# A change to a kernel

A Trainium2 kernel in raw Bass. Each change is traced through the code before it is run; then its result is given, and at the end why.

## The inputs

From the reference program:

~~~python
kernel_name = 'mk_sandwich_d1_jaxref_r2_2a031b'
~~~

The reference program's inputs, by name, type and shape:

~~~text
L0_attn_x: float32 [4, 2048, 512]
L0_attn_Wq: float32 [512, 512]
L0_attn_bq: float32 [512]
L0_attn_Wk: float32 [512, 512]
L0_attn_bk: float32 [512]
L0_attn_Wv: float32 [512, 512]
L0_attn_bv: float32 [512]
L0_attn_Wo: float32 [512, 512]
L0_attn_bo: float32 [512]
L0_ffn_weight: float32 [512, 512]
L0_ffn_bias: float32 [512]
L0_ffn_so_conv_w: float32 [128, 4]
L0_ffn_so_conv_b: float32 [128]
L0_ffn_so_gamma: float32 [128]
L0_ffn_so_beta: float32 [128]
L0_ffn_so_lin_w: float32 [512, 128]
L0_ffn_so_lin_b: float32 [512]
L0_ffn_si_conv_w: float32 [128, 4]
L0_ffn_si_conv_b: float32 [128]
L0_ffn_si_gamma: float32 [128]
L0_ffn_si_beta: float32 [128]
L0_ffn_si_lin_w: float32 [512, 128]
L0_ffn_si_lin_b: float32 [512]
~~~

## The kernel

This version passes the check below. Parts that the changes do not touch are left out, as marked.

~~~python
from contextlib import ExitStack
import numpy as np
import concourse.bass as bass
from concourse import mybir
F32 = mybir.dt.float32
F16 = mybir.dt.float16
ALU = mybir.AluOpType
ACT = mybir.ActivationFunctionType
AX = mybir.AxisListType
P = 128
B, S, D = 4, 2048, 512
G = D // 4
C = D // P
TILES = S // P
GROUP = 4
GROUPS = TILES // GROUP
TOPK = 32
EPS = 1e-5
NEG = 10000.0
W_SCALE = 2.0 ** 8
A_SCALE = 2.0 ** 5
P_SCALE = 2.0 ** 13
QKV_DOWN = A_SCALE / (W_SCALE * W_SCALE)
S_SCALE = 1.0 / (A_SCALE * A_SCALE * float(np.sqrt(np.float32(D))))
V_DOWN = 1.0 / W_SCALE
O_GAIN = P_SCALE * A_SCALE
FF_SCALE = W_SCALE * W_SCALE
def chunks_of(t):
    return t // GROUP + 1
NG = B * GROUPS
TS = B * TILES
HALF = 8
HALVES = HALF * (NG + 1) + 4
VQK = ("v", "q", "k")
def chunks(T):
    return T % TILES // GROUP + 1
def chunk_at(T, j):
    return sum(chunks(u) for u in range(T)) + j
def width(T, j):
    return min(512, P * (T % TILES + 1) - 512 * j)
def vqk_at(kind, g, c):
    return 3 * C * g + C * VQK.index(kind) + c
def stages(H):
    g, h = divmod(H, HALF)
    kind, c = (VQK + ("vo",))[h // 2], 2 * (h % 2)
    return [(kind, g, c), (kind, g, c + 1)] if g < NG else []
def s_tile(H):
    g, h = divmod(H, HALF)
    if h == 7 and g < NG:
        return GROUP * g
    if h in (0, 2, 4) and 0 < g <= NG:
        return GROUP * (g - 1) + 1 + h // 2
    return None
def pv_tile(H):
    g, h = divmod(H, HALF)
    if h in (1, 3, 5, 6) and 0 < g <= NG:
        return GROUP * (g - 1) + (1, 3, 5, 6).index(h)
    return None
def due(H, lag):
    g, h = divmod(H - lag, HALF)
    if h in (2, 3, 5, 6) and 0 < g <= NG:
        return GROUP * (g - 1) + (2, 3, 5, 6).index(h)
    return None
def pe_items(H):
    attention = []
    if s_tile(H) is not None:
        attention = [("s", s_tile(H), j) for j in range(chunks(s_tile(H)))]
    if pv_tile(H) is not None:
        attention = [("pv", pv_tile(H), j) for j in range(chunks(pv_tile(H)))]
    items = stages(H) + attention if H % HALF < 2 else attention + stages(H)
    if due(H, 4) == 0:
        items.append(("x", 0))
    return items
class Count:
    def __init__(self, sem, step=1):
        self.sem, self.step = sem, step
    def at(self, i):
        return (i + 1) * self.step
def need(eng, signal, i):
    if i >= 0:
        eng.wait_ge(signal.sem, signal.at(i))
def layer_block(nc, x, wqkvo, bqkv, bo, ffw, ffb, linw, linb, convw, chan, ident, negid, mask, out):
    ctx = ExitStack()
    with ctx:
        def sem(name):
            return ctx.enter_context(nc.semaphore(name))
        def sig(name, step=1):
            return Count(sem(name), step)
        x1_d = nc.dram_tensor("x1_scratch", [TS, P, D], F32, kind="Internal").ap()
        h2_d = nc.dram_tensor("h2_scratch", [TS, P, D], F32, kind="Internal").ap()
        xc_d = nc.dram_tensor("xc_scratch", [TS, P, 2 * P], F32, kind="Internal").ap()
        x_t = x.rearrange("b (t p) d -> (b t) p d", p=P)
        psum = ctx.enter_context(nc.psum_tensor("psum", [P, 8, 512], F32))
        M_BANK = [psum[:, n, :] for n in range(6)]
        Y_BANK = [psum[:, n, :] for n in (6, 7)]
        def keep(name, shape, dt):
            return ctx.enter_context(nc.sbuf_tensor(name, shape, dt))
        idn = keep("idn", [P, P], F32)
        chan_s = keep("chan_s", [P, 2, 3], F32)
        csum = keep("csum", [P, 2, 2 * P], F32)
        dsq = keep("dsq", [P, 2, 2, 2 * P], F32)
        rowmean = keep("rowmean", [P, 1], F32)
        expo = keep("expo", [P, 8], F32)
        with ExitStack() as actx:
            def sa(name, shape, dt):
                return actx.enter_context(nc.sbuf_tensor(name, shape, dt))
            w_hi = sa("w_hi", [P, 4, C, D], F16)
            w_lo = sa("w_lo", [P, 4, C, D], F16)
            hT = sa("hT", [P, 2, 2, C, 512], F16)
            xg = sa("xg", [P, GROUP, D], F32)
            hhl = sa("hhl", [P, GROUP, 2, D], F16)
            raw = sa("raw", [P, 2, D], F32)
            vT = sa("vT", [P, 2, C, 512], F16)
            qT = sa("qT", [P, 2, 2, C, 512], F16)
            kT = sa("kT", [P, 2, C, S], F16)
            v = sa("v", [P, 2, TILES, D], F16)
            sS = sa("sS", [P, 2, S], F32)
            phl = sa("phl", [P, 4, 2, 512], F16)
            pT = sa("pT", [P, 4, 2, 512], F16)
            ob = sa("ob", [P, 2, D], F32)
            xr = sa("xr", [P, 4, D], F32)
            hb = sa("hb", [P, 2, D], F32)
            prod = sa("prod", [P, D], F32)
            avg = sa("avg", [P, P], F32)
            pilot = sa("pilot", [P, 2 * P], F32)
            bo_b = sa("bo_b", [P, D], F32)
            cw_b = sa("cw_b", [P, 2, D], F32)
            mask_s = sa("mask_s", [P, 512], F32)
            bqkv_s = sa("bqkv_s", [P, 3, C], F32)
            st1 = sa("st1", [P, GROUP, 6], F32)
            mv1 = sa("mv1", [P, 2, GROUP, 2], F32)
            ve1 = sa("ve1", [P, GROUP], F32)
            rs1 = sa("rs1", [P, 2, GROUP], F32)
            pm = sa("pm", [P, 3, 4], F32)
            nm = sa("nm", [P, 3], F32)
            ssum = sa("ssum", [P, 3], F32)
            rcp = sa("rcp", [P, 2], F32)
            st2 = sa("st2", [P, 6], F32)
            mv2 = sa("mv2", [P, 2, 2], F32)
            ve2 = sa("ve2", [P, 1], F32)
            rs2 = sa("rs2", [P, 2, 2], F32)
            st3 = sa("st3", [P, 6], F32)
            mv3 = sa("mv3", [P, 2, 2], F32)
            ve3 = sa("ve3", [P, 1], F32)
            rs3 = sa("rs3", [P, 2, 1], F32)
        with ExitStack() as bctx:
            def sc(name, shape, dt):
                return bctx.enter_context(nc.sbuf_tensor(name, shape, dt))
            fw = sc("fw", [P, 2, C, D], F16)
            lw = sc("lw", [P, 2, D], F32)
            lb = sc("lb", [2, 2, D], F16)
            lb_raw = sc("lb_raw", [2, 2, D], F32)
            lb_hi = sc("lb_hi", [2, 2, D], F16)
            ones = sc("ones", [2, P], F16)
            ffb_b = sc("ffb_b", [P, D], F32)
            nid = sc("nid", [P, P], F16)
            wstage = sc("wstage", [P, C, D], F32)
            xcg = sc("xcg", [P, 2, GROUP, 2, P], F32)
            h2 = sc("h2", [P, 4, D], F32)
            x1 = sc("x1", [P, 4, D], F32)
            bn_sq = sc("bn_sq", [P, 2], F32)
            bn_mean = sc("bn_mean", [P, 2], F32)
            bn_var = sc("bn_var", [P, 2], F32)
            bn_ve = sc("bn_ve", [P, 2], F32)
            bn_sc = sc("bn_sc", [P, 2], F32)
            bn_bi = sc("bn_bi", [P, 2], F32)
            warm = sc("warm", [P, 1], F32)
            xa = sc("xa", [P, 2, GROUP, 2, P], F32)
            h2T = sc("h2T", [P, 2, 2, C, P], F16)
            xsT = sc("xsT", [P, 2, 2, C, P], F16)
            ex = sc("ex", [P, 4, 2, D], F32)
            cut = sc("cut", [P, 2, 2, D], F32)
            rest = sc("rest", [P, 2, 2, D], F32)
            sel = sc("sel", [P, 2, 2, D], F32)
            xs = sc("xs", [P, 2, D], F32)
            zz = sc("zz", [P, 8, D], F32)
            t_in = sc("t_in", [P, 2, D], F32)
            zn = sc("zn", [P, 2, D], F32)
            junk = sc("junk", [P, D], F32)
            m8 = sc("m8", [P, 2, 8], F32)
            e8 = sc("e8", [P, 2, 8], F32)
            c8 = sc("c8", [P, 2, 3, 8], F32)
            nmx = sc("nmx", [P, 2], F32)
            den = sc("den", [P, 2, 2], F32)
            rden = sc("rden", [P, 4, 2], F32)
            zsum = sc("zsum", [P, 2], F32)
            zneg = sc("zneg", [P, 4], F32)
            zsq = sc("zsq", [P, 2], F32)
            zvar = sc("zvar", [P, 1], F32)
            zsc = sc("zsc", [P, 2, 2], F32)
        m_items = [i for H in range(HALVES) for i in pe_items(H) if i[0] != "pv"]
        m_place = {i: n for n, i in enumerate(m_items)}
        const_in, bias_in = sem("const_in"), sem("bias_in")
        w_in = [sem(f"w_in_{w}") for w in "qkvo"]
        setup_bias, setup_pool = sem("setup_bias"), sem("setup_pool")
        w_hi_ok, w_lo_ok = sig("w_hi_ok"), sig("w_lo_ok")
        xg_in = [sig(f"xg_in{j}", 16) for j in range(GROUP)]
        hT_in = [sig(f"hT_in{j}", 32) for j in range(GROUP)]
        pT_in = [sig(f"pT_in{j}", 32) for j in range(4)]
        xr_in = [sig(f"xr_in{j}", 16) for j in range(4)]
        x1_out = [sig(f"x1_out{j}", 16) for j in range(4)]
        h2_out = [sig(f"h2_out{j}", 16) for j in range(2)]
        xc_out = [sig(f"xc_out{j}", 16) for j in range(2)]
        ln_stat = sig("ln_stat")
        ln_mv = sig("ln_mv")
        ln_ve = sig("ln_ve")
        ln_rs = sig("ln_rs")
        hn_ok = sig("hn_ok")
        h_hi = sig("h_hi")
        h_lo = sig("h_lo")
        vqk_ps = sig("vqk_ps")
        vqk_ev = sig("vqk_ev")
        vqk_lo = sig("vqk_lo")
        vo_ps = sig("vo_ps")
        vo_hi = sig("vo_hi")
        vo_lo = sig("vo_lo")
        s_ps = sig("s_ps")
        s_ev = sig("s_ev")
        nm_ok = sig("nm_ok")
        p_ok = sig("p_ok")
        p_hi = sig("p_hi")
        p_lo = sig("p_lo")
        pv_ps = sig("pv_ps")
        rcp_ok = sig("rcp_ok")
        o_ev = sig("o_ev")
        relu_ok = sig("relu_ok")
        st2_ok = sig("st2_ok")
        mv2_ok = sig("mv2_ok")
        ve2_ok = sig("ve2_ok")
        rsd2_ok = sig("rsd2_ok")
        rs2_ok = sig("rs2_ok")
        n_ok = sig("n_ok")
        x1_ok = sig("x1_ok")
        st3_ok = sig("st3_ok")
        mv3_ok = sig("mv3_ok")
        ve3_ok = sig("ve3_ok")
        rs3_ok = sig("rs3_ok")
        h2_ok = sig("h2_ok")
        pr_ok = sig("pr_ok")
        xc_ok = sig("xc_ok")
        x_ps = sig("x_ps")
        x_ev = sig("x_ev")
        dev_ok = sig("dev_ok")
        dsq_ok = sig("dsq_ok")
        csum_ok = sig("csum_ok")
        sums_ps = sem("sums_ps")
        dev_last, sq_last = sig("dev_last"), sig("sq_last")
        def deviation_of(T):
            return (dev_ok, T) if T < TS - 2 else (dev_last, T - TS + 2)
        def m_bank(item):
            return M_BANK[m_place[item] % 6]
        def m_freed(item):
            kind, *rest = item
            if kind in VQK:
                return vqk_ev, vqk_at(kind, *rest)
            if kind == "vo":
                return vo_lo, GROUP * rest[0] + rest[1]
            if kind == "s":
                return s_ev, chunk_at(*rest)
            return x_ev, rest[0]
        def ln_call(g, j):
            return j if g == 0 else GROUP - 1 + g
        passed = sem("passed")
        def wait_apart(eng, signal, value):
            eng.wait_ge(signal.sem, value)
            eng.sem_inc(passed, 1)
        w_stage = v[:].rearrange("p h t n -> p (h t n)").bitcast(F32).rearrange("p (w c n) -> p w c n", w=4, c=C)
        W_ORDER = (2, 0, 1, 3)
        LAG_IN, LAG_Z, LAG_STAT, LAG_NORM, LAG_OUT = 2, 3, 4, 5, 6
        TOP_STEPS = 2 * (2 * (TOPK // 8) - 1)
        lin_in, ffw_in = sem("lin_in"), sem("ffw_in")
        lb_ok, fw_hi = sem("lb_ok"), sem("fw_hi")
        lin_lo, fw_lo = sem("lin_lo"), sem("fw_lo")
        bn_stat, bn_ok_b = sem("bn_stat"), sem("bn_ok_b")
        xc_in = [sig(f"xc_in{n}", 16) for n in range(2)]
        h2_in = [sig(f"h2_in{n}", 16) for n in range(4)]
        x1_in = [sig(f"x1_in{n}", 16) for n in range(4)]
        out_st = [sig(f"out_st{n}", 16) for n in range(2)]
        gelu_ok = sig("gelu_ok")
        lg_ps = sig("lg_ps")
        mx_ok = sig("mx_ok")
        nmx_ok = sig("nmx_ok")
        e8_ok = sig("e8_ok")
        ex_ok = sig("ex_ok")
        top_ok = sig("top_ok")
        rden_ok = sig("rden_ok")
        sel_ok = sig("sel_ok")
        xs_ok = sig("xs_ok")
        hT_ps = sig("hT_ps")
        hT_hi = sig("hT_hi")
        hm_ps = sig("hm_ps")
        hT_lo = sig("hT_lo")
        xT_ps = sig("xT_ps")
        xT_hi = sig("xT_hi")
        xm_ps = sig("xm_ps")
        xT_lo = sig("xT_lo")
        full_ps = sig("full_ps")
        tf_ok = sig("tf_ok")
        t1_ok = sig("t1_ok")
        in_ps = sig("in_ps")
        tin_ok = sig("tin_ok")
        z0_ok = sig("z0_ok")
        z_ok = sig("z_ok")
        zsum_ok = sig("zsum_ok")
        zneg_ok = sig("zneg_ok")
        zsq_ok = sig("zsq_ok")
        zvar_ok = sig("zvar_ok")
        zrs_ok = sig("zrs_ok")
        zsc_ok = sig("zsc_ok")
        zn_ok = sig("zn_ok")
        out_ok = sig("out_ok")
        L_BANK = [psum[:, n, :] for n in (0, 1)]
        HT_BANK, XT_BANK = psum[:, 2, :], psum[:, 3, :]
        F_BANK, I_BANK = psum[:, 4, :], psum[:, 5, :]
        X_BANKS = psum[:, 6:8, :].rearrange("p b (t r n) -> p (b t) r n", t=2, r=2)
        S_BANK = psum[:, 5, :]
        ct_ps = sig("ct_ps")
        OUT, IN = 0, 1
        PREP = HALF * NG
        def gelu_at(n):
            return 0 if n == 0 else n // GROUP + 1
        def live(i, lag):
            return 0 <= i - lag < TS
        with nc.Block() as block:
            @block.sync
            def _(sp):
                def load_x(g, j):
                    need(sp, h_lo, GROUP * (g - 1) + j)
                    sp.dma_start(xg[:, j, :], x_t[GROUP * g + j]).then_inc(xg_in[j].sem, 16)
                def transpose_h(g, j):
                    need(sp, vqk_ps, vqk_at("k", g - 2, C - 1))
                    sp.wait_ge(h_lo.sem, h_lo.at(GROUP * g + j))
                    for a in range(2):
                        sp.dma_start_transpose(hT[:, g % 2, a, :, P * j:P * (j + 1)], hhl[:, j, a, :]).then_inc(hT_in[j].sem, 16)
                def transpose_p(T):
                    for j in range(chunks(T)):
                        n, w = chunk_at(T, j), width(T, j)
                        need(sp, pv_ps, n - 4)
                        sp.wait_ge(p_lo.sem, p_lo.at(n))
                        for a in range(2):
                            sp.dma_start_transpose(pT[:, n % 4, a, 0:w].rearrange("p (c n) -> p c n", n=P), phl[:, n % 4, a, 0:w]) \
                                .then_inc(pT_in[n % 4].sem, 16)
                def load_residual(T):
                    need(sp, x1_out[T % 4], T // 4 - 1)
                    need(sp, h2_ok, T - 4)
                    sp.dma_start(xr[:, T % 4, :], x_t[T]).then_inc(xr_in[T % 4].sem, 16)
                def store_x1(T):
                    sp.wait_ge(x1_ok.sem, x1_ok.at(T))
                    sp.dma_start(x1_d[T], xr[:, T % 4, :]).then_inc(x1_out[T % 4].sem, 16)
                def store_h2(T):
                    sp.wait_ge(h2_ok.sem, h2_ok.at(T))
                    sp.dma_start(h2_d[T], hb[:, T % 2, :]).then_inc(h2_out[T % 2].sem, 16)
                def store_xc(T):
                    signal, i = deviation_of(T)
                    sp.wait_ge(signal.sem, signal.at(i))
                    sp.dma_start(xc_d[T], dsq[:, T % 2, 0, :]).then_inc(xc_out[T % 2].sem, 16)
                def rows_of(H):
                    for lag, move in ((-1, load_residual), (2, store_x1), (4, store_h2), (5, store_xc)):
                        if due(H, lag) is not None:
                            move(due(H, lag))
                def load_conv(k):
                    need(sp, ct_ps, k - 2)
                    for n in range(2):
                        sp.wait_ge(xc_out[n].sem, xc_out[n].at((GROUP * k + 2 + n) // 2))
                    sp.dma_start(xcg[:, k % 2].rearrange("p t r n -> p t (r n)"),
                                 xc_d[GROUP * k:GROUP * (k + 1)].rearrange("t p n -> p t n")).then_inc(xc_in[k % 2].sem, 16)
                def load_h2(n):
                    need(sp, xs_ok, n - 4)
                    need(sp, hT_ps, n - 4)
                    sp.wait_ge(h2_out[n % 2].sem, h2_out[n % 2].at(n // 2))
                    sp.dma_start(h2[:, n % 4, :], h2_d[n]).then_inc(h2_in[n % 4].sem, 16)
                def load_x1(n):
                    need(sp, out_ok, n - 4)
                    sp.wait_ge(x1_out[n % 4].sem, x1_out[n % 4].at(n // 4))
                    sp.dma_start(x1[:, n % 4, :], x1_d[n]).then_inc(x1_in[n % 4].sem, 16)
                def store(n):
                    sp.wait_ge(out_ok.sem, out_ok.at(n))
                    sp.dma_start(out[n], zn[:, n % 2, :]).then_inc(out_st[n % 2].sem, 16)
# ... lines 379 to 383 left out
                for j in range(GROUP):
                    transpose_h(0, j)
                for dst, src in ((bo_b[:], bo), (mask_s[:], mask), (idn[:], ident), (chan_s[:], chan), (cw_b[:], convw)):
                    sp.dma_start(dst, src).then_inc(const_in, 16)
                for j in range(GROUP):
# ... lines 389 to 433 left out
            def _(pe):
                def three(outp, n, total, stat, mov):
                    for k, (a, c) in enumerate(((0, 0), (0, 1), (1, 0))):
                        mm = nc.tensor.matmul(outp, stat(a), mov(c), start=(n == 0 and k == 0),
                                              stop=(n == total - 1 and k == 2))
                    return mm
                def take_m(item):
                    n = m_place[item]
                    if n >= 6:
                        signal, i = m_freed(m_items[n - 6])
                        pe.wait_ge(signal.sem, signal.at(i))
                    return m_bank(item)
                def project(kind, g, c):
# ... lines 447 to 453 left out
                    for n in range(C):
                        mm = three(bank, n, C, lambda a: (w_hi, w_lo)[a][:, w, n, P * c:P * (c + 1)], lambda a: h[:, a, n, :])
                    mm.then_inc(vqk_ps.sem, 1)
                def values(g, j):
                    bank = take_m(("vo", g, j))
                    if j == 0:
                        pe.wait_ge(vqk_lo.sem, vqk_lo.at(vqk_at("v", g, C - 1)))
                        if g == 0:
                            pe.wait_ge(w_lo_ok.sem, w_lo_ok.at(3))
                    for n in range(C):
                        mm = three(bank, n, C, lambda a: vT[:, a, n, P * j:P * (j + 1)], lambda a: (w_hi, w_lo)[a][:, 3, n, :])
                    mm.then_inc(vo_ps.sem, 1)
                def scores(T, j):
                    bank, w = take_m(("s", T, j)), width(T, j)
                    if j == 0:
                        pe.wait_ge(vqk_lo.sem, vqk_lo.at(vqk_at("k", T // GROUP, C - 1)))
                    q = qT[:, T // GROUP % 2]
                    for n in range(C):
                        mm = three(bank[:, 0:w], n, C, lambda a: q[:, a, n, P * (T % GROUP):P * (T % GROUP + 1)],
                                   lambda a: kT[:, a, n, 512 * j:512 * j + w])
                    mm.then_inc(s_ps.sem, 1)
                def product(T, j):
                    n, t = chunk_at(T, j), T % TILES
                    if j == 0:
                        pe.wait_ge(vo_lo.sem, vo_lo.at(T))
                        need(pe, o_ev, T - 2)
                    pe.wait_ge(pT_in[n % 4].sem, pT_in[n % 4].at(n // 4))
                    for k in range(width(T, j) // P):
                        mm = three(Y_BANK[T % 2], GROUP * j + k, t + 1, lambda a: pT[:, n % 4, a, P * k:P * (k + 1)],
                                   lambda a: v[:, a, GROUP * j + k, :])
                    mm.then_inc(pv_ps.sem, 1)
                def pilot_mean(T):
                    bank = take_m(("x", T))
                    pe.wait_ge(xc_ok.sem, xc_ok.at(2 * T + 1))
                    pe.wait_ge(setup_pool, 3)
                    nc.tensor.matmul(bank[:, 0:2 * P], avg[:], dsq[:, T % 2, 0, :], start=True, stop=True).then_inc(x_ps.sem, 1)
# ... lines 490 to 502 left out
                def conv_columns(k):
                    pe.wait_ge(xc_in[k % 2].sem, xc_in[k % 2].at(k // 2))
                    need(pe, gelu_ok, -1 if k < 1 else gelu_at(GROUP * (k - 1) + 3))
                    for j in range(GROUP):
                        for s in range(2):
                            mm = nc.tensor.matmul(X_BANKS[:, j, s, :], xcg[:, k % 2, j, s, :], idn[:], is_transpose=True,
                                                  start=(j % 2 == 0 and s == 0), stop=(j % 2 == 1 and s == 1), skip_group_check=True)
                    mm.then_inc(ct_ps.sem, 1)
                def channel_sums():
                    def add(src, m, s, first, last):
                        return nc.tensor.matmul(S_BANK[:, 2 * m + s:2 * m + s + 1], src[:, m, P * s:P * (s + 1)], rowmean[:],
                                                start=first, stop=last, skip_group_check=True)
                    pe.wait_ge(vo_lo.sem, vo_lo.at(TS - 1))
                    pe.wait_ge(s_ev.sem, s_ev.at(chunk_at(TS, 0) - 1))
                    pe.wait_ge(csum_ok.sem, csum_ok.at(TS - 3))
                    for m in range(2):
                        for s in range(2):
                            add(csum, m, s, m + s == 0, False)
                    for T in (TS - 2, TS - 1):
                        for m, ready in ((0, dev_last), (1, sq_last)):
                            pe.wait_ge(ready.sem, ready.at(T - TS + 2))
                            for s in range(2):
                                mm = add(dsq[:, T % 2], m, s, False, T == TS - 1 and m + s == 2)
                    mm.then_inc(sums_ps, 1)
                pe.wait_ge(lin_in, 16 * 3)
                pe.wait_ge(lin_lo, 1)
# ... lines 529 to 531 left out
                def logits(n):
                    slot, j = (n // GROUP) % 2, n % GROUP
                    pe.wait_ge(gelu_ok.sem, gelu_ok.at(gelu_at(n)))
                    for s in range(2):
                        need(pe, ex_ok, 2 * n - 2 + s)
                        nc.tensor.matmul(L_BANK[s], ones[:], lb[:, s, :], start=True, stop=False)
                        nc.tensor.matmul(L_BANK[s], xa[:, slot, j, s, :], lw[:, s, :], start=False, stop=True).then_inc(lg_ps.sem, 1)
                def transposed(src, bank, signal):
                    for c in range(C):
                        mm = nc.tensor.matmul(bank[:, P * c:P * (c + 1)], src[:, P * c:P * (c + 1)], idn[:],
                                              is_transpose=True, start=(c == 0), stop=(c == C - 1), skip_group_check=True)
                    mm.then_inc(signal.sem, 1)
                def less_hi(bank, hi, signal):
                    nc.tensor.matmul(bank, nid[:], hi.rearrange("p c n -> p (c n)"), start=False, stop=True,
                                     skip_group_check=True).then_inc(signal.sem, 1)
                def expand(bank, pair, signal):
                    for c in range(C):
                        mm = three(bank, c, C, lambda a: pair[:, a, c, :], lambda a: fw[:, a, c, :])
                    mm.then_inc(signal.sem, 1)
                logits(0)
# ... lines 552 to 582 left out
            def _(act):
                def weight_hi(n):
                    w = W_ORDER[n]
                    act.wait_ge(w_in[w], 16)
                    nc.scalar.activation(w_hi[:, w], w_stage[:, w], ACT.Copy, scale=W_SCALE).then_inc(w_hi_ok.sem, 1)
                def hi_h(g, j):
                    act.wait_ge(hn_ok.sem, hn_ok.at(GROUP * g + j))
                    need(act, hT_in[j], g - 1)
                    nc.scalar.activation(hhl[:, j, 0, :], xg[:, j, :], ACT.Copy).then_inc(h_hi.sem, 1)
# ... lines 592 to 601 left out
                def hi_vo(g, j):
                    T = GROUP * g + j
                    act.wait_ge(vo_ps.sem, vo_ps.at(T))
                    nc.scalar.activation(v[:, 0, T % TILES, :], m_bank(("vo", g, j)), ACT.Copy, scale=V_DOWN).then_inc(vo_hi.sem, 1)
                def exponential(T):
                    w = P * (T % TILES + 1)
                    act.wait_ge(nm_ok.sem, nm_ok.at(T))
                    nc.scalar.activation(sS[:, T % 2, 0:w], sS[:, T % 2, 0:w], ACT.Exp, bias=nm[:, T % 3:T % 3 + 1],
                                         accum_out=ssum[:, T % 3:T % 3 + 1]).then_inc(p_ok.sem, 1)
                def hi_p(T, part):
                    for j in range(chunks(T))[part]:
                        n, w = chunk_at(T, j), width(T, j)
                        act.wait_ge(p_ok.sem, p_ok.at(T))
                        need(act, pT_in[n % 4], n // 4 - 1)
                        nc.scalar.activation(phl[:, n % 4, 0, 0:w], sS[:, T % 2, 512 * j:512 * j + w], ACT.Copy, scale=P_SCALE) \
                            .then_inc(p_hi.sem, 1)
                def relu_o(T):
                    act.wait_ge(o_ev.sem, o_ev.at(T))
                    nc.scalar.activation(ob[:, T % 2, :], ob[:, T % 2, :], ACT.Relu).then_inc(relu_ok.sem, 1)
                def normed(T):
                    act.wait_ge(rs2_ok.sem, rs2_ok.at(T))
                    nc.scalar.activation(ob[:, T % 2, :], ob[:, T % 2, :], ACT.Identity, bias=rs2[:, T % 2, 1:2],
                                         scale=rs2[:, T % 2, 0:1]).then_inc(n_ok.sem, 1)
                def pilot_out(T):
                    act.wait_ge(x_ps.sem, x_ps.at(T))
                    nc.scalar.activation(pilot[:], m_bank(("x", T))[:, 0:2 * P], ACT.Copy).then_inc(x_ev.sem, 1)
# ... lines 628 to 688 left out
                def gelu(k, j0, j1):
                    slot = k % 2
                    act.wait_ge(ct_ps.sem, ct_ps.at(k))
                    need(act, lg_ps, 2 * GROUP * (k - 1) - 1)
                    for s in range(2):
                        i = nc.scalar.activation(xa[:, slot, j0:j1, s, :], X_BANKS[:, j0:j1, s, :], ACT.Gelu, bias=bn_bi[:, s:s + 1],
                                                 scale=bn_sc[:, s:s + 1])
                    i.then_inc(gelu_ok.sem, 1)
# ... lines 697 to 709 left out
                def half(k, before, bank, dst, after):
                    act.wait_ge(before.sem, before.at(k))
                    nc.scalar.activation(dst, bank.rearrange("p (c n) -> p c n", c=C), ACT.Copy, scale=W_SCALE) \
                        .then_inc(after.sem, 1)
# ... lines 714 to 762 left out
            def _(dve):
                def weight_lo(n):
                    w = W_ORDER[n]
                    dve.wait_ge(w_hi_ok.sem, w_hi_ok.at(n))
                    nc.vector.scalar_tensor_tensor(w_lo[:, w], w_stage[:, w], W_SCALE, w_hi[:, w], ALU.mult, ALU.subtract) \
                        .then_inc(w_lo_ok.sem, 1)
                def ln_stats(g, j):
                    dve.wait_ge(xg_in[j].sem, xg_in[j].at(g))
                    nc.vector.bn_stats(st1[:, j, :], xg[:, j, :]).then_inc(ln_stat.sem, 1)
                    wait_apart(dve, ln_stat, ln_stat.at(GROUP * g + j))
                    nc.vector.bn_aggr(mv1[:, g % 2, j, :], st1[:, j, :]).then_inc(ln_mv.sem, 1)
                def ln_norm(g, j):
                    dve.wait_ge(ln_rs.sem, ln_rs.at(ln_call(g, j)))
                    nc.vector.tensor_scalar(xg[:, j, :], xg[:, j, :], mv1[:, g % 2, j, 0:1], rs1[:, g % 2, j:j + 1],
                                            ALU.subtract, ALU.mult).then_inc(hn_ok.sem, 1)
                def lo_vqk(kind, g, c):
                    n = vqk_at(kind, g, c)
                    dst = {"v": vT[:, :, c, :], "q": qT[:, g % 2, :, c, :],
                           "k": kT[:, :, c, 512 * (g % GROUPS):512 * (g % GROUPS + 1)]}[kind]
                    dve.wait_ge(vqk_ev.sem, vqk_ev.at(n))
                    nc.vector.tensor_tensor(dst[:, 1], raw[:, n % 2, :], dst[:, 0], ALU.subtract).then_inc(vqk_lo.sem, 1)
                def lo_vo(g, j):
                    T = GROUP * g + j
                    dve.wait_ge(vo_hi.sem, vo_hi.at(T))
                    nc.vector.scalar_tensor_tensor(v[:, 1, T % TILES, :], m_bank(("vo", g, j)), V_DOWN, v[:, 0, T % TILES, :],
                                                   ALU.mult, ALU.subtract).then_inc(vo_lo.sem, 1)
                def score_rows(T):
                    last = chunks(T) - 1
                    for j in range(chunks(T)):
# ... lines 792 to 796 left out
                        if j < last:
                            nc.vector.tensor_scalar(dst, src, S_SCALE, None, ALU.mult, ALU.max,
                                                    accum_out=pm[:, T % 3, j:j + 1]).then_inc(s_ev.sem, 1)
                        else:
                            nc.vector.tensor_tensor_reduce(out=dst, in0=src, in1=mask_s[:, 512 - w:512], scale=S_SCALE,
                                                           scalar=-3e38, op0=ALU.add, op1=ALU.max,
                                                           accum_out=pm[:, T % 3, j:j + 1]).then_inc(s_ev.sem, 1)
                    dve.wait_ge(s_ev.sem, s_ev.at(chunk_at(T, last)))
                    nc.vector.tensor_reduce(nm[:, T % 3:T % 3 + 1], pm[:, T % 3, 0:last + 1], AX.X, ALU.max,
                                            negate=True).then_inc(nm_ok.sem, 1)
                def lo_p(T, part):
                    for j in range(chunks(T))[part]:
                        n, w = chunk_at(T, j), width(T, j)
                        dve.wait_ge(p_hi.sem, p_hi.at(n))
                        nc.vector.scalar_tensor_tensor(phl[:, n % 4, 1, 0:w], sS[:, T % 2, 512 * j:512 * j + w], P_SCALE,
                                                       phl[:, n % 4, 0, 0:w], ALU.mult, ALU.subtract).then_inc(p_lo.sem, 1)
                def bias_o(T):
                    dve.wait_ge(p_ok.sem, p_ok.at(T))
                    nc.vector.reciprocal(rcp[:, T % 2:T % 2 + 1], ssum[:, T % 3:T % 3 + 1]).then_inc(rcp_ok.sem, 1)
                    dve.wait_ge(pv_ps.sem, pv_ps.at(chunk_at(T + 1, 0) - 1))
                    dve.wait_ge(rcp_ok.sem, rcp_ok.at(T))
                    need(dve, x1_ok, T - 2)
                    nc.vector.scalar_tensor_tensor(ob[:, T % 2, :], Y_BANK[T % 2], rcp[:, T % 2:T % 2 + 1], bo_b[:], ALU.mult, ALU.add) \
                        .then_inc(o_ev.sem, 1)
                def attention_stats(T):
                    dve.wait_ge(relu_ok.sem, relu_ok.at(T))
                    nc.vector.bn_stats(st2[:], ob[:, T % 2, :]).then_inc(st2_ok.sem, 1)
                    wait_apart(dve, st2_ok, st2_ok.at(T))
                    nc.vector.bn_aggr(mv2[:, T % 2, :], st2[:]).then_inc(mv2_ok.sem, 1)
                def residual_stats(T):
                    dve.wait_ge(x1_ok.sem, x1_ok.at(T))
                    nc.vector.bn_stats(st3[:], xr[:, T % 4, :]).then_inc(st3_ok.sem, 1)
                    wait_apart(dve, st3_ok, st3_ok.at(T))
                    nc.vector.bn_aggr(mv3[:, T % 2, :], st3[:]).then_inc(mv3_ok.sem, 1)
                def convolution(T):
# ... lines 832 to 834 left out
                    nc.vector.tensor_scalar(hb[:, T % 2, :], xr[:, T % 4, :], mv3[:, T % 2, 0:1], rs3[:, T % 2, 0:1],
                                            ALU.subtract, ALU.mult).then_inc(h2_ok.sem, 1)
                    for r in range(2):
                        dve.wait_ge(h2_ok.sem, h2_ok.at(T))
                        need(dve, xc_ok, 2 * T + r - 1)
                        nc.vector.tensor_tensor(prod[:], hb[:, T % 2, :], cw_b[:, r, :], ALU.mult).then_inc(pr_ok.sem, 1)
                        dve.wait_ge(pr_ok.sem, pr_ok.at(2 * T + r))
                        need(dve, xc_out[T % 2], T // 2 - 1)
                        need(dve, csum_ok, T - 2)
                        nc.vector.tensor_reduce(dsq[:, T % 2, 0, P * r:P * (r + 1)], prod[:].rearrange("p (g f) -> p g f", f=4),
                                                AX.X, ALU.add).then_inc(xc_ok.sem, 1)
                    if T >= TS - 2:
                        deviations(T)
                def deviations(T):
                    dve.wait_ge(xc_ok.sem, xc_ok.at(2 * T + 1))
                    nc.vector.tensor_tensor(dsq[:, T % 2, 0, :], dsq[:, T % 2, 0, :], pilot[:], ALU.subtract).then_inc(dev_last.sem, 1)
                    dve.wait_ge(dev_last.sem, dev_last.at(T - TS + 2))
                    nc.vector.tensor_tensor(dsq[:, T % 2, 1, :], dsq[:, T % 2, 0, :], dsq[:, T % 2, 0, :], ALU.mult) \
                        .then_inc(sq_last.sem, 1)
                def late(H, *steps):
                    for lag, step in steps:
                        if due(H, lag) is not None:
                            step(due(H, lag))
# ... lines 858 to 861 left out
                dve.wait_ge(bias_in, 16)
                nc.vector.tensor_scalar(bqkv_s[:], bqkv_s[:], A_SCALE, None, ALU.mult).then_inc(setup_bias, 1)
                for n in range(4):
                    weight_lo(n)
                dve.wait_ge(const_in, 16 * 5)
                nc.vector.tensor_scalar(bo_b[:], bo_b[:], O_GAIN, None, ALU.mult).then_inc(setup_bias, 1)
                dve.wait_ge(setup_bias, 2)
                ln_stats(1, 0)
                ln_stats(1, 1)
                first, rest_of = slice(0, 2), slice(2, 4)
                for H in range(HALVES):
                    g, h = divmod(H, HALF)
                    s, st = s_tile(H), stages(H)
                    if h == 0:
                        if st:
                            lo_vqk(*st[0])
                        late(H, (2, residual_stats))
                        if st:
                            lo_vqk(*st[1])
                        if s is not None:
                            score_rows(s)
                        late(H, (3, convolution))
                    elif h == 1:
                        early = s_tile(H - 1)
                        for n, part in ((0, first), (1, rest_of)):
                            if st:
                                lo_vqk(*st[n])
                            if early is not None:
                                lo_p(early, part)
                        late(H, (3, convolution))
                        if g + 1 < NG:
                            ln_stats(g + 1, 2)
                            ln_stats(g + 1, 3)
                    elif h == 2:
                        if s is not None:
                            score_rows(s)
                        if st:
                            lo_vqk(*st[0])
                        late(H, (0, bias_o))
                        if s is not None:
                            lo_p(s, first)
                        if st:
                            lo_vqk(*st[1])
                        if s is not None:
                            lo_p(s, rest_of)
                        if g + 1 < NG:
                            for j in range(GROUP):
                                ln_norm(g + 1, j)
                    elif h == 4:
                        if s is not None:
                            score_rows(s)
                        if st:
                            lo_vqk(*st[0])
                        late(H, (1, attention_stats))
                        if s is not None:
                            lo_p(s, first)
                        if st:
                            lo_vqk(*st[1])
                        if s is not None:
                            lo_p(s, rest_of)
                        late(H, (2, residual_stats))
                    elif h == 7:
                        if s is not None:
                            score_rows(s)
                        if st:
                            lo_vo(*st[0][1:])
                        late(H, (1, attention_stats))
                        if s is not None:
                            lo_p(s, first)
                        if st:
                            lo_vo(*st[1][1:])
                        if s is not None:
                            lo_p(s, rest_of)
                        late(H, (2, residual_stats))
                        if g + 2 < NG:
                            ln_stats(g + 2, 0)
                            ln_stats(g + 2, 1)
                    else:
                        late(H, (3, convolution), (1, attention_stats), (2, residual_stats))
                        for n in range(2):
                            if st:
                                if h == 6:
                                    lo_vo(*st[n][1:])
                                else:
                                    lo_vqk(*st[n])
                            if n == 0:
                                late(H, (0, bias_o))
                    if H == PREP + 3:
                        nc.vector.memset(ones[:], -1.0 / W_SCALE)
                        dve.wait_ge(lb_ok, 2)
                        nc.vector.scalar_tensor_tensor(lb[:], lb_hi[:], idn[0:2, 1:2], lb_raw[:], ALU.mult, ALU.subtract) \
                            .then_inc(lin_lo, 1)
                    if H == PREP + 5:
                        dve.wait_ge(ffw_in, 16 * 2)
                        nc.vector.tensor_scalar(ffb_b[:], ffb_b[:], FF_SCALE, None, ALU.mult)
                        dve.wait_ge(fw_hi, 1)
                        nc.vector.scalar_tensor_tensor(fw[:, 1], wstage[:], W_SCALE, fw[:, 0], ALU.mult, ALU.subtract) \
                            .then_inc(fw_lo, 1)
                for n, op in enumerate((
                        lambda: nc.vector.tensor_scalar(bn_mean[:], S_BANK[:, 0:2], 1.0, None, ALU.mult),
                        lambda: nc.vector.tensor_tensor(bn_sq[:], bn_mean[:], bn_mean[:], ALU.mult),
                        lambda: nc.vector.tensor_tensor(bn_var[:], S_BANK[:, 2:4], bn_sq[:], ALU.subtract),
                        lambda: nc.vector.tensor_scalar(bn_ve[:], bn_var[:], 0.0, EPS, ALU.max, ALU.add))):
                    if n:
                        dve.wait_ge(bn_stat, n)
                    else:
                        dve.wait_ge(sums_ps, 1)
                    op().then_inc(bn_stat, 1)
                def largest(n):
                    for s in range(2):
                        wait_apart(dve, lg_ps, lg_ps.at(2 * n + s))
                        nc.vector.max(m8[:, s, :], L_BANK[s]).then_inc(mx_ok.sem, 1)
                def top(n):
                    first = TOP_STEPS * n
                    def remove(k, s, dst, eight, src):
                        if k == 0:
                            dve.wait_ge(ex_ok.sem, ex_ok.at(2 * n + s))
                        if k == 6:
                            need(dve, sel_ok, 2 * (n - 2) + 1)
                        if first + 2 * k + s >= 2:
                            wait_apart(dve, top_ok, top_ok.at(first + 2 * k + s - 2))
                        nc.vector.match_replace(dst, eight, src, 0.0).then_inc(top_ok.sem, 1)
                    def next_eight(k, s, dst, src):
                        wait_apart(dve, top_ok, top_ok.at(first + 2 * k + s - 2))
                        nc.vector.max(dst, src).then_inc(top_ok.sem, 1)
                    for s in range(2):
                        remove(0, s, cut[:, s, 0, :], e8[:, s, :], ex[:, n % 4, s, :])
                    for s in range(2):
                        next_eight(1, s, c8[:, s, 0, :], cut[:, s, 0, :])
                    for s in range(2):
                        remove(2, s, cut[:, s, 1, :], c8[:, s, 0, :], cut[:, s, 0, :])
                    nc.vector.reciprocal(rden[:, n % 4, :], den[:, n % 2, :]).then_inc(rden_ok.sem, 1)
                    if n + 1 < TS:
                        largest(n + 1)
                    for s in range(2):
                        next_eight(3, s, c8[:, s, 1, :], cut[:, s, 1, :])
                    for s in range(2):
                        remove(4, s, cut[:, s, 0, :], c8[:, s, 1, :], cut[:, s, 1, :])
                    for s in range(2):
                        next_eight(5, s, c8[:, s, 2, :], cut[:, s, 0, :])
                    for s in range(2):
                        remove(6, s, rest[:, n % 2, s, :], c8[:, s, 2, :], cut[:, s, 0, :])
                largest(0)
                for n in range(TS):
                    top(n)
            @block.gpsimd
            def _(pool):
                nc.gpsimd.memset(expo[:], -0.5).then_inc(setup_pool, 1)
                nc.gpsimd.memset(rowmean[:], 1.0 / (TS * P)).then_inc(setup_pool, 1)
                nc.gpsimd.memset(avg[:], 1.0 / P).then_inc(setup_pool, 1)
                nc.gpsimd.memset(csum[:], 0.0).then_inc(setup_pool, 1)
                def ln_scale(g, j, count):
                    wait_apart(pool, ln_mv, ln_mv.at(GROUP * g + j + count - 1))
                    n = ln_call(g, j)
                    nc.gpsimd.tensor_scalar(ve1[:, j:j + count], mv1[:, g % 2, j:j + count, 1], EPS, W_SCALE ** -2, ALU.add, ALU.mult) \
                        .then_inc(ln_ve.sem, 1)
                    pool.wait_ge(ln_ve.sem, ln_ve.at(n))
                    nc.gpsimd.tensor_tensor(rs1[:, g % 2, j:j + count], ve1[:, j:j + count], expo[:, 0:count], ALU.pow) \
                        .then_inc(ln_rs.sem, 1)
                def lo_h(g, j):
                    pool.wait_ge(h_hi.sem, h_hi.at(GROUP * g + j))
                    nc.gpsimd.tensor_tensor(hhl[:, j, 1, :], xg[:, j, :], hhl[:, j, 0, :], ALU.subtract).then_inc(h_lo.sem, 1)
                def attention_scale(T):
                    m = mv2[:, T % 2, :]
                    wait_apart(pool, mv2_ok, mv2_ok.at(T))
                    nc.gpsimd.tensor_scalar(ve2[:], m[:, 1:2], EPS * O_GAIN * O_GAIN, None, ALU.add).then_inc(ve2_ok.sem, 1)
                    pool.wait_ge(ve2_ok.sem, ve2_ok.at(T))
                    nc.gpsimd.tensor_tensor(rs2[:, T % 2, 0:1], ve2[:], expo[:, 0:1], ALU.pow).then_inc(rsd2_ok.sem, 1)
                    wait_apart(pool, rsd2_ok, rsd2_ok.at(T))
                    nc.gpsimd.tensor_scalar(rs2[:, T % 2, 1:2], m[:, 0:1], rs2[:, T % 2, 0:1], -1.0, ALU.mult, ALU.mult) \
                        .then_inc(rs2_ok.sem, 1)
                def residual(T):
                    pool.wait_ge(n_ok.sem, n_ok.at(T))
                    pool.wait_ge(xr_in[T % 4].sem, xr_in[T % 4].at(T // 4))
                    nc.gpsimd.tensor_tensor(xr[:, T % 4, :], ob[:, T % 2, :], xr[:, T % 4, :], ALU.add).then_inc(x1_ok.sem, 1)
                def second_scale(T):
                    wait_apart(pool, mv3_ok, mv3_ok.at(T))
                    nc.gpsimd.tensor_scalar(ve3[:], mv3[:, T % 2, 1:2], EPS, None, ALU.add).then_inc(ve3_ok.sem, 1)
                    pool.wait_ge(ve3_ok.sem, ve3_ok.at(T))
                    nc.gpsimd.tensor_tensor(rs3[:, T % 2, :], ve3[:], expo[:, 0:1], ALU.pow).then_inc(rs3_ok.sem, 1)
                def channel_sum(T):
                    pool.wait_ge(x_ev.sem, x_ev.at(0))
                    wait_apart(pool, xc_ok, xc_ok.at(2 * T + 1))
                    nc.gpsimd.tensor_tensor(dsq[:, T % 2, 0, :], dsq[:, T % 2, 0, :], pilot[:], ALU.subtract).then_inc(dev_ok.sem, 1)
                    pool.wait_ge(dev_ok.sem, dev_ok.at(T))
                    nc.gpsimd.tensor_tensor(dsq[:, T % 2, 1, :], dsq[:, T % 2, 0, :], dsq[:, T % 2, 0, :], ALU.mult) \
                        .then_inc(dsq_ok.sem, 1)
                    pool.wait_ge(dsq_ok.sem, dsq_ok.at(T))
                    need(pool, csum_ok, T - 1)
                    nc.gpsimd.tensor_tensor(csum[:], csum[:], dsq[:, T % 2], ALU.add).then_inc(csum_ok.sem, 1)
                pool.wait_ge(setup_pool, 4)
                for j in range(GROUP):
                    ln_scale(0, j, 1)
                for j in range(GROUP):
                    lo_h(0, j)
                for H in range(HALVES):
                    g, h = divmod(H, HALF)
                    if h == 1 and g + 1 < NG:
                        ln_scale(g + 1, 0, GROUP)
                    if due(H, 1) is not None:
                        attention_scale(due(H, 1))
                    if due(H, 2) is not None:
                        second_scale(due(H, 2))
                    if due(H, 1) is not None:
                        residual(due(H, 1))
                    if due(H, 4) is not None and due(H, 4) < TS - 2:
                        channel_sum(due(H, 4))
                    if h == 3 and g + 1 < NG:
                        for j in range(GROUP):
                            lo_h(g + 1, j)
                pool.wait_ge(bn_stat, 4)
                for n, op in enumerate((
                        lambda: nc.gpsimd.tensor_tensor(bn_ve[:], bn_ve[:], expo[:, 0:2], ALU.pow),
                        lambda: nc.gpsimd.tensor_tensor(bn_sc[:], bn_ve[:], chan_s[:, :, 1], ALU.mult),
                        lambda: nc.gpsimd.tensor_tensor(bn_bi[:], bn_mean[:], bn_sc[:], ALU.mult),
                        lambda: nc.gpsimd.tensor_tensor(bn_bi[:], chan_s[:, :, 2], bn_bi[:], ALU.subtract))):
                    if n:
                        pool.wait_ge(bn_ok_b, n)
                    op().then_inc(bn_ok_b, 1)
                pool.wait_ge(fw_lo, 1)
                for i in range(TS + LAG_OUT):
                    if live(i, 1):
                        k = i - 1
                        slot = k % 2
                        pool.wait_ge(top_ok.sem, top_ok.at(TOP_STEPS * (k + 1) - 1))
                        need(pool, xs_ok, k - 2)
                        nc.gpsimd.tensor_tensor(sel[:, slot, IN, :], ex[:, k % 4, IN, :], rest[:, slot, IN, :], ALU.subtract) \
                            .then_inc(sel_ok.sem, 1)
                        pool.wait_ge(sel_ok.sem, sel_ok.at(2 * k))
                        need(pool, xT_ps, k - 2)
                        pool.wait_ge(h2_in[k % 4].sem, h2_in[k % 4].at(k // 4))
                        nc.gpsimd.tensor_tensor(xs[:, slot, :], sel[:, slot, IN, :], h2[:, k % 4, :], ALU.mult).then_inc(xs_ok.sem, 1)
                        need(pool, t1_ok, k - 2)
                        nc.gpsimd.tensor_tensor(sel[:, slot, OUT, :], ex[:, k % 4, OUT, :], rest[:, slot, OUT, :], ALU.subtract) \
                            .then_inc(sel_ok.sem, 1)
                        pool.wait_ge(sel_ok.sem, sel_ok.at(2 * k + 1))
                        pool.wait_ge(tf_ok.sem, tf_ok.at(k))
                        nc.gpsimd.tensor_tensor(zz[:, k % 8, :], zz[:, k % 8, :], sel[:, slot, OUT, :], ALU.mult).then_inc(t1_ok.sem, 1)
                    if live(i, LAG_Z):
                        k = i - LAG_Z
                        z = zz[:, k % 8, :]
                        pool.wait_ge(tin_ok.sem, tin_ok.at(k))
                        pool.wait_ge(t1_ok.sem, t1_ok.at(k))
                        nc.gpsimd.tensor_tensor(z, z, t_in[:, k % 2, :], ALU.add).then_inc(z0_ok.sem, 1)
                        pool.wait_ge(z0_ok.sem, z0_ok.at(k))
                        nc.gpsimd.tensor_tensor(z, z, ffb_b[:], ALU.add).then_inc(z_ok.sem, 1)
                    if live(i, LAG_NORM):
                        k = i - LAG_NORM
                        wait_apart(pool, zsq_ok, zsq_ok.at(k))
                        nc.gpsimd.tensor_scalar(zvar[:], zsq[:, k % 2:k % 2 + 1], 1.0 / D, EPS * FF_SCALE * FF_SCALE, ALU.mult,
                                                ALU.add).then_inc(zvar_ok.sem, 1)
                        pool.wait_ge(zvar_ok.sem, zvar_ok.at(k))
                        nc.gpsimd.tensor_tensor(zsc[:, k % 2, 0:1], zvar[:], expo[:, 0:1], ALU.pow).then_inc(zrs_ok.sem, 1)
                        pool.wait_ge(zrs_ok.sem, zrs_ok.at(k))
                        nc.gpsimd.tensor_tensor(zsc[:, k % 2, 1:2], zneg[:, k % 4:k % 4 + 1], zsc[:, k % 2, 0:1], ALU.mult) \
                            .then_inc(zsc_ok.sem, 1)
                    if live(i, LAG_OUT):
                        k = i - LAG_OUT
                        pool.wait_ge(zn_ok.sem, zn_ok.at(k))
                        pool.wait_ge(x1_in[k % 4].sem, x1_in[k % 4].at(k // 4))
                        nc.gpsimd.tensor_tensor(zn[:, k % 2, :], zn[:, k % 2, :], x1[:, k % 4, :], ALU.add).then_inc(out_ok.sem, 1)
OUT_ROWS = B * TILES
def kernel(**inputs):
    import concourse.bacc as bacc
    from concourse.bass_utils import run_bass_kernel_spmd
    def a(name):
        return np.asarray(inputs["L0_" + name])
    def rows(v):
        return np.ascontiguousarray(np.broadcast_to(v.reshape(1, -1), (P, v.size)))
    def columns(v):
        return v.reshape(-1, P).T
    ident = np.eye(P, dtype=np.float32)
    negid = (-np.eye(P) / W_SCALE).astype(np.float16)
    mask = np.zeros((P, 512), np.float32)
    mask[:, 384:] = np.where(np.arange(P)[None, :] > np.arange(P)[:, None], -NEG / S_SCALE, 0.0)
    arrays = {
        "x": a("attn_x"),
        "wqkvo": np.stack([a("attn_W" + w) for w in "qkvo"]),
        "bqkv": np.ascontiguousarray(np.stack([columns(a("attn_b" + w)) for w in "qkv"], 1)),
        "bo": rows(a("attn_bo")),
        "ffw": a("ffn_weight"), "ffb": rows(a("ffn_bias")),
        "linw": np.ascontiguousarray(np.stack([a("ffn_so_lin_w").T, a("ffn_si_lin_w").T], 1)),
        "linb": np.stack([np.stack([a("ffn_so_lin_b"), a("ffn_si_lin_b")])] * 2),
        "convw": np.ascontiguousarray(np.stack([rows(a("ffn_so_conv_w").ravel()), rows(a("ffn_si_conv_w").ravel())], 1)),
        "chan": np.ascontiguousarray(np.stack([np.stack([a(f"ffn_{s}_{n}") for n in ("conv_b", "gamma", "beta")], 1)
                                               for s in ("so", "si")], 1)),
        "ident": ident, "negid": negid, "mask": mask,
    }
    nc = bacc.Bacc("TRN2", target_bir_lowering=False, num_devices=1, dynamic_dma_scratch_size=1024)
    aps = [nc.dram_tensor(n, v.shape, mybir.dt.from_np(v.dtype), kind="ExternalInput").ap() for n, v in arrays.items()]
    out = nc.dram_tensor("out", [OUT_ROWS, P, D], F32, kind="ExternalOutput").ap()
    layer_block(nc, *aps, out)
    r = run_bass_kernel_spmd(nc, [arrays], core_ids=[0])
    return np.asarray(r.results[0]["out"])[:B * TILES].reshape(B, S, D)
~~~

## The check

Each version is built for the chip and then run in the instruction-level simulator with its race detector on. The run must end, and the outputs must be finite and agree with the reference within bounds. A version can fail by a data race, a semaphore race, a deadlock, NaN or inf, wrong values, a read of memory that it has not written, or a refusal by the build. The simulator fills memory that was never written with NaN and refuses most reads of bytes that still belong to an earlier tile. The race detector takes semaphore waits and drains, with what follows from them, as order. Queue order serves between TensorE's matmuls and transposes, except in the row-tile case below; on another engine it does not order a compute instruction's write after an earlier compute instruction's read, whatever the distance. It also counts as data races, when nothing orders them, two engines on one PSUM bank and 32-partition quadrant, reads included; two matmuls from different row tiles of one tiling mode into one bank and quadrant; and two Pool instructions in which different Q7 cores both read or both write the same 16 partitions, the cores being counted from each operand's start partition. A wait on an engine's compute instruction covers its earlier compute instructions. Most reads of SBUF or PSUM bytes last written under another tensor's name are refused, padding included.

## Change 1, to the kernel above

~~~diff
--- before.py
+++ after.py
@@ -159,6 +159,7 @@
             h2 = sc("h2", [P, 4, D], F32)
             x1 = sc("x1", [P, 4, D], F32)
             bn_sq = sc("bn_sq", [P, 2], F32)
+            bn_dev = sc("bn_dev", [P, 2], F32)
             bn_mean = sc("bn_mean", [P, 2], F32)
             bn_var = sc("bn_var", [P, 2], F32)
             bn_ve = sc("bn_ve", [P, 2], F32)
@@ -243,7 +244,7 @@
         dev_ok = sig("dev_ok")
         dsq_ok = sig("dsq_ok")
         csum_ok = sig("csum_ok")
-        sums_ps = sem("sums_ps")
+        sums_ps, bn_off = sem("sums_ps"), sem("bn_off")
         dev_last, sq_last = sig("dev_last"), sig("sq_last")
         def deviation_of(T):
             return (dev_ok, T) if T < TS - 2 else (dev_last, T - TS + 2)
@@ -958,8 +959,8 @@
                         nc.vector.scalar_tensor_tensor(fw[:, 1], wstage[:], W_SCALE, fw[:, 0], ALU.mult, ALU.subtract) \
                             .then_inc(fw_lo, 1)
                 for n, op in enumerate((
-                        lambda: nc.vector.tensor_scalar(bn_mean[:], S_BANK[:, 0:2], 1.0, None, ALU.mult),
-                        lambda: nc.vector.tensor_tensor(bn_sq[:], bn_mean[:], bn_mean[:], ALU.mult),
+                        lambda: nc.vector.tensor_scalar(bn_dev[:], S_BANK[:, 0:2], 1.0, None, ALU.mult),
+                        lambda: nc.vector.tensor_tensor(bn_sq[:], bn_dev[:], bn_dev[:], ALU.mult),
                         lambda: nc.vector.tensor_tensor(bn_var[:], S_BANK[:, 2:4], bn_sq[:], ALU.subtract),
                         lambda: nc.vector.tensor_scalar(bn_ve[:], bn_var[:], 0.0, EPS, ALU.max, ALU.add))):
                     if n:
@@ -1069,6 +1070,11 @@
                     if h == 3 and g + 1 < NG:
                         for j in range(GROUP):
                             lo_h(g + 1, j)
+                pool.wait_ge(bn_stat, 1)
+                nc.gpsimd.tensor_tensor(bn_mean[:], bn_dev[:], chan_s[:, :, 0], ALU.add).then_inc(bn_off, 1)
+                pool.wait_ge(bn_off, 1)
+                nc.gpsimd.tensor_tensor(bn_mean[:], bn_mean[:], chan_s[:, :, 0], ALU.subtract).then_inc(bn_off, 1)
+                pool.wait_ge(bn_off, 2)
                 pool.wait_ge(bn_stat, 4)
                 for n, op in enumerate((
                         lambda: nc.gpsimd.tensor_tensor(bn_ve[:], bn_ve[:], expo[:, 0:2], ALU.pow),
~~~

### Trace

1. Hunks in order.
- Hunk one adds `bn_dev`, [P, 2] F32, between `bn_sq` and `bn_mean` in the second SBUF group, so `bn_mean` and everything after it move up by one small slot.
- Hunk two adds the semaphore `bn_off`.
- Hunk three makes VectorE write `bn_dev` from `S_BANK[:, 0:2]` and square `bn_dev` into `bn_sq`.
- Hunk four adds two Pool adds/subtracts that write `bn_mean` from `bn_dev` and `chan_s[:, :, 0]`, with waits on `bn_stat` 1 and `bn_off` 1 and 2.

2. Layout. Does the shift put a tensor over live bytes of the first group? Offsets from the common base: `fw` to `x1` sum to 8192+4096+2048+4096+2048+256+2048+256+8192+8192+8192+8192 = 55808. The small tensors sit from 55808, inside `xg` (49152 to 57344). The insertion moves later tensors by 8 bytes, or 32 if padded. `xa` stays from about 56 K to 64 K over `xg` and `hhl`; `ex` starts near 72 K inside `vT` (69632 to 77824); `zz` spans roughly 117.3 K to 133.7 K over `kT` and `v`. No start or end lies within 32 bytes of a first-group boundary, so each tensor covers the same old tensors as before. `warm` also stays within `xg`, which group NG-1 used last.

3. Space. The first group is larger (it runs past 208 K with `hb`, while the second ends near 144 K), so the peak does not grow. The named semaphores come to about 135 with `bn_off`, of the 256 on the core, of which some are reserved.

4. Old users of the bytes under `bn_dev` and `bn_mean`. `xg` was last read by `hi_h` on ScalarE and `lo_h` on Pool for g = 15. Could a Pool write to `bn_mean` race with Pool's own earlier read, which queue order does not settle? `bn_stat` 1 follows `dve.wait_ge(sums_ps, 1)`. The sums follow `pe.wait_ge(vo_lo.sem, vo_lo.at(TS - 1))`, and those values derive from `hT`, whose transposes waited for `h_lo` of each tile; `lo_h` itself waited for `h_hi`. The whole chain precedes both writes.

5. VectorE chain by hand. n = 0 waits `sums_ps` 1, writes `bn_dev`, `bn_stat` becomes 1. n = 1 waits 1, reads `bn_dev` twice, writes `bn_sq`, becomes 2. n = 2 waits 2 and reads `S_BANK[:, 2:4]` with `bn_sq`; one PSUM input only. n = 3 waits 3, writes `bn_ve`, becomes 4. The same-engine read-after-write that the Trainium skill's VectorE page says needs a semaphore has one at every link. `bn_dev` has no later writer, so Pool's concurrent read beside VectorE's read at n = 1 is read against read.

6. Pool chain by hand. `pool.wait_ge(bn_stat, 1)`: only op 0 can supply the first increment, since op 1 waits for it. The add reads `bn_dev` (written) and writes `bn_mean`; `bn_off` = 1. The wait for 1 precedes the subtraction that reads and rewrites `bn_mean` at equal addresses; `bn_off` = 2. The wait for 2 precedes the `bn_bi` product that reads `bn_mean`. No VectorE instruction names `bn_mean` any more, so Pool writes race with nothing printed. Part of the ScalarE code is left out; the printed `gelu` takes only `bn_bi` and `bn_sc`.

7. Is `chan_s` loaded by then? Pool has no `const_in` wait of its own. VectorE executed `dve.wait_ge(const_in, 16 * 5)`, covering all five constant DMAs, before its `bn_stat` increments, so `bn_stat` 1 carries that order to Pool. No writer of `chan_s` exists later.

8. Operand legality. Both Pool ops use SBUF only, fp32, full 128 partitions; `chan_s[:, :, 0]` is [P, 2] with step 3, dim 0 stepping one row. Each Q7 core stays on its own 16 partitions, and the waits separate the two instructions anyway. The sums in `S_BANK` are still read by VectorE alone.

9. Deadlock? Pool stops at `bn_stat` 1 after its H loop. The sums need `csum_ok.at(TS - 3)`, from `channel_sum(61)` inside that loop, and `dev_last`/`sq_last` from VectorE. `xs_ok` and later Pool signals are not needed for the sums. The wait was previously for 4 at the same place, so blocking at 1 then 4 adds no cycle.

10. Values. `bn_mean` = (dev + b) − b, which equals dev up to rounding at about 2^-24 of |dev + b|. Variance still uses the exact `bn_dev`: `bn_sq` = dev². The stored columns are deviations from `pilot`, without conv bias, so the mean in `beta - mean * sc` must also be without it, and the subtraction restores that. An error near 1e-7 for a bias of ordinary size is negligible.

11. Forecast. No fault emerges. The riskiest new access is Pool's read of `bn_dev` with its write of `bn_mean` over old `xg` bytes; `pool.wait_ge(bn_stat, 1)` closes both, and `pool.wait_ge(bn_off, 2)` closes the later read. The version should pass.

Verdict before the run: it passes the check (chance of passing: 95 in 100).

### Result

The version passed the check. It also gave the right result on a Trainium2 chip.

## Why change 1 passed

A near version was refused by the build:

~~~text
AssertionError: tensor_tensor: in0 and in1 cannot both be in PSUM; an instruction reads at most one non-scalar input from PSUM (copy one to SBUF first)
  line 1156, in kernel: layer_block(nc, *aps, out)
  line 762, in layer_block: @block.vector
  line 969, in _: op().then_inc(bn_stat, 1)
  line 962, in <lambda>: lambda: nc.vector.tensor_tensor(bn_sq[:], S_BANK[:, 0:2], S_BANK[:, 0:2], ALU.mult),
~~~

From that version to this one:

~~~diff
--- before.py
+++ after.py
@@ -160,4 +160,5 @@
             x1 = sc("x1", [P, 4, D], F32)
             bn_sq = sc("bn_sq", [P, 2], F32)
+            bn_dev = sc("bn_dev", [P, 2], F32)
             bn_mean = sc("bn_mean", [P, 2], F32)
             bn_var = sc("bn_var", [P, 2], F32)
@@ -959,6 +960,6 @@
                             .then_inc(fw_lo, 1)
                 for n, op in enumerate((
-                        lambda: nc.vector.tensor_tensor(bn_mean[:], S_BANK[:, 0:2], chan_s[:, :, 0], ALU.add),
-                        lambda: nc.vector.tensor_tensor(bn_sq[:], S_BANK[:, 0:2], S_BANK[:, 0:2], ALU.mult),
+                        lambda: nc.vector.tensor_scalar(bn_dev[:], S_BANK[:, 0:2], 1.0, None, ALU.mult),
+                        lambda: nc.vector.tensor_tensor(bn_sq[:], bn_dev[:], bn_dev[:], ALU.mult),
                         lambda: nc.vector.tensor_tensor(bn_var[:], S_BANK[:, 2:4], bn_sq[:], ALU.subtract),
                         lambda: nc.vector.tensor_scalar(bn_ve[:], bn_var[:], 0.0, EPS, ALU.max, ALU.add))):
@@ -1071,6 +1072,8 @@
                             lo_h(g + 1, j)
                 pool.wait_ge(bn_stat, 1)
+                nc.gpsimd.tensor_tensor(bn_mean[:], bn_dev[:], chan_s[:, :, 0], ALU.add).then_inc(bn_off, 1)
+                pool.wait_ge(bn_off, 1)
                 nc.gpsimd.tensor_tensor(bn_mean[:], bn_mean[:], chan_s[:, :, 0], ALU.subtract).then_inc(bn_off, 1)
-                pool.wait_ge(bn_off, 1)
+                pool.wait_ge(bn_off, 2)
                 pool.wait_ge(bn_stat, 4)
                 for n, op in enumerate((
~~~

The place most easily broken is the square of the channel means. They come out of PSUM in `S_BANK[:, 0:2]`, and the near version squared them there with both inputs in PSUM. The build refused it: "in0 and in1 cannot both be in PSUM". The message states the rule, and the Trainium skill's PSUM page gives the hardware reason: VectorE takes at most one tensor input from PSUM, and a second reads as zeros with no error.

Here `tensor_scalar(bn_dev[:], S_BANK[:, 0:2], 1.0, ...)` reads PSUM once into SBUF, and the square takes `bn_dev[:]` twice. The `bn_var` op pairs `S_BANK[:, 2:4]` with SBUF `bn_sq[:]`.

`bn_dev` also lets Pool, which cannot touch PSUM, do the add. `pool.wait_ge(bn_stat, 1)` orders Pool's read after the copy, because op 1 waits for that increment. The `bn_off` waits at 1 and 2 order the in-place subtract and the later `bn_bi` product. VectorE's `const_in` wait at 80 precedes `bn_stat`, so `chan_s` has landed. Adding and then subtracting the same bias leaves the mean unchanged up to rounding, and the variance uses the unrounded `bn_dev`.

The trace in hindsight. The forecast was right. Steps 5 and 8 decided it: at most one PSUM input in each VectorE op, SBUF only on Pool. Step 6 closed the new Pool chain and step 7 the load of `chan_s`.

Recounted: 55808 bytes up to `bn_sq`, `xg` from 49152 to 57344, and 135 semaphores with `bn_off`.

Step 4 rested partly on the `project` lines left out, which link `hT` to its transposes. Step 6 admitted unseen ScalarE code that might name `bn_mean`. The simulator run found no race on either, and step 10's rounding stayed within the bounds. The chip run gave the right result too.

To carry over. When a VectorE operation on matmul results is rewritten, count its non-scalar PSUM inputs: in a `tensor_tensor` two are refused, even if they are the same slice; as the message puts it, copy one to SBUF first. If Pool then takes over part of the work, check that it reads that SBUF copy behind a wait on the copy's increment.
